# A change to a kernel

A Trainium2 kernel in raw Bass. Each change is traced through the code before it is run; then its result is given, and at the end why.

## The kernel

This version passes the check below. Parts that the changes do not touch are left out, as marked.

~~~python
from contextlib import ExitStack
import concourse.bass as bass
from concourse import mybir
ALU = mybir.AluOpType
ACT = mybir.ActivationFunctionType
AX = mybir.AxisListType.X
F32 = mybir.dt.float32
F16 = mybir.dt.float16
BF16 = mybir.dt.bfloat16
I32 = mybir.dt.int32
P = 128
LO = 2048.0
class Count:
    def __init__(self, eng, sem):
        self.eng, self.sem, self.n, self.base = eng, sem, 0, 0
    def add(self, ins):
        ins.then_inc(self.sem, 1)
        self.n += 1
        return ins
# ... lines 20 to 26 left out
def gnn_kernel(nc, x, dst, edges, We, be, W1, b1, gamma, beta, W2, b2, Wl, bl, Wr, br, Wg, att_s, att_d, bias_g, out):
    N, D = out.shape
    E = dst.shape[0]
    DE = edges.shape[1] - 2
    T = -(-N // P)
# ... lines 32 to 43 left out
    H = att_s.shape[1]
    TP = T * P
# ... lines 46 to 59 left out
    NG = 5
    NT = T // NG
    BANKS = ((0, 3, 2, 4, 5), (1, 0, 3, 2, 4), (5, 1, 0, 3, 2), (4, 5, 1, 0, 2), (3, 4, 5, 1, 2))
# ... lines 63 to 69 stand in the diff
    PART = ((0, 0, 6), (1, 2, 6), (1, 6, 11), (2, 6, 11), (2, 11, 13), (3, 9, 13))
    NODES = ((0, 6), (2, 11), (6, 13), (9, 13))
    WIDE = [(T * (b_ - a_) + 1) // 2 * 2 for a_, b_ in NODES]
    OK = [sum(WIDE[:k]) for k in range(K + 1)]
# ... lines 74 to 80 left out
    GS = H * D + H
# ... lines 82 to 85 left out
    with ExitStack() as ctx:
        def sb(name, shape, dt):
            return ctx.enter_context(nc.sbuf_tensor(name, shape, dt))
        def ps(name, shape, dt=F32):
            return ctx.enter_context(nc.psum_tensor(name, shape, dt))
        def sem(name):
            return ctx.enter_context(nc.semaphore(name))
        C = sb("C", [P, T, TP], F16)
        eaT = sb("eaT", [P, TP], F32)
        spare = sb("spare", [P, NG * P // 2], F32)
        ident = spare[:, P:2 * P]
        ident16 = spare[:, 2 * P:NG * P // 2].bitcast(F16)
        row64 = sb("row64", [S1, 1], F32)
        eps_c = sb("eps_c", [P, 1], F32)
        wts = sb("wts", [P, 6 * D], F32)
# ... lines 101 to 103 left out
        vecs = sb("vecs", [D, 3], F32)
        wlr = wts[0:D, 3 * D:5 * D]
        wlrT = wts[:, 5 * D:6 * D]
        cold = sb("cold", [P, GS + H + 12 * T + 3 * D], F32)
        wg = cold[:, 0:H * D].rearrange("p (h d) -> p h d", h=H)
        wa = cold[:, H * D:GS + H].rearrange("p (e h) -> p e h", e=2)
        nrm = cold[:, GS + H:GS + H + 12 * T].rearrange("p (a t) -> p a t", t=T)
        biases = cold[:, GS + H + 12 * T:].rearrange("p (a d) -> p a d", d=D)
        starts_row = nrm[0:1].rearrange("p a t -> p (a t)")[:, 0:256].bitcast(I32)
        small = sb("small", [P, 64], F32)
        mv = sb("mv", [P, NG, 2], F32)
        onesP = sb("onesP", [P, 1], F32)
        one16 = sb("one16", [P, 1], BF16)
        chk = sb("chk", [P, 3], F32)
        chk1 = sb("chk1", [1, 8], F32)
        flag = sb("flag", [1, 2], I32)
        sd = sb("sd", [P, NG], F32)
        with ExitStack() as built:
# ... lines 122 to 126 left out
            dl16 = bb("dl16", [P, WG, K], F16)
            raw = bb("raw", [P, 2, WG, K, EC], I32)
            iota_p = bb("iota_p", [P, P], F16)
            iota_key = bb("iota_key", [P, OK[K]], F16)
            iota_j = bb("iota_j", [P, W, 2], F16)
# ... lines 132 to 142 left out
            ohp = bb("ohp", [P, SLOTS * U, K, P], F16)
            ohk = bb("ohk", [P, SLOTS * U, OK[K]], F16)
            ohj = bb("ohj", [P, 2, W, NC], F16)
            eahl = bb("eahl", [P, NC, 2 * DE + 1], F16)
            key2 = bb("key2", [P, 2, WG, K, 2], F16)
            pl2 = bb("pl2", [P, 2, WG, K, 2], F16)
        xs = sb("xs", [P, T, D], F32)
        with ExitStack() as layers:
            def lb(name, shape, dt):
                return layers.enter_context(nc.sbuf_tensor(name, shape, dt))
            GH = lb("GH", [P, 2, T, 2 * D], F16)
# ... lines 154 to 161 left out
        F = sb("F", [P, T, 4 * S1], F16)
        FN = sb("FN", [P, T, 2 * S1], F16)
        Mr = sb("Mr", [P, RB, NG * P], F16)
        Nr1 = sb("Nr1", [P, NG * P], F16)
# ... lines 166 to 172 stand in the diff
        rd = sb("rd", [P, NG], F32)
        asad = sb("asad", [P, 2, H, T], F32)
        ex = sb("ex", [P, 4, H, T], F32)
        E2 = ex[:].rearrange("p (a b) h t -> p a b h t", b=2)[:, :, 0]
        Vx1 = sb("Vx1", [P, NT, 2, S1], F32)
        acc = xs
        xT = eaT[:, 0:TP // 2].bitcast(F16)
        VW = 2 * NT * S1
        Vx = (eaT[:, TP // 2:TP // 2 + VW].rearrange("p (t e c) -> p t e c", e=2, t=NT), Vx1[:])
        nadS = (eaT[:, TP // 2 + VW:TP // 2 + VW + NG * P], cold[:, 0:NG * P])
        rest_ = eaT[:, TP // 2 + VW + NG * P:TP]
# ... lines 184 to 186 left out
        own16 = rest_[0:1, H * T + 4 * NG:H * T + 4 * NG + P // 2].bitcast(F16)
        att = z[:].rearrange("p s n c -> p (s n c)")[:, 0:2 * H * D].rearrange("p (e h d) -> p e h d", e=2, h=H)
        wsq = z[:].rearrange("p s n c -> p (s n c)")[:, 2 * H * D:2 * H * D + GS + H]
        w32 = zT[:].rearrange("p s c -> p (s c)")[:, 0:GS + H]
        w16 = zT[:].rearrange("p s c -> p (s c)")[:, 2 * P * 2:2 * P * 2 + (GS + H) // 2].bitcast(F16)
        l16 = zT[:].rearrange("p s c -> p (s c)")[:, 3 * P * 2:3 * P * 2 + (GS + H) // 2].bitcast(F16)
        amax = sb("amax", [P, 2, 2 * H], F32)
        Cs = C[:].rearrange("p t j -> p (t j)")
        place = [0]
        def gb(n, dt):
            a = place[0]
            place[0] += n * (1 if dt == F16 else 2)
            place[0] += place[0] % 2
            v_ = Cs[:, a:a + n * (1 if dt == F16 else 2)]
            return v_ if dt == F16 else v_.bitcast(dt)
        gb(P, F16)
        g_zero = gb(512, F16)
        g_iota = gb(TP, F32)
        g_jid = gb(T, F32)
        g_ohd = gb(TP, F16)
        g_ohs = gb(TP, F16)
        g_oh32 = gb(TP, F32)
        g_raw = gb(DE + 2, I32)
        g_sd = gb(2, F32)
        g_ea = gb(2 * DE + 2, F16)
        g_one = gb(2, F16)
        g_tmp = gb(DE, F32)
        g_rows = gb(2 * D, F16)
        g_tabs = gb(T * GS, F32).rearrange("p (t c) -> p t c", c=GS)
        g_tabd = gb(T * 2 * H, F32).rearrange("p (t c) -> p t c", c=2 * H)
        g_rs = gb(GS, F32)
# ... lines 218 to 225 left out
        g_rhs = gb(S1, F32)
        g_ws = gb(3 * T * H, F32).rearrange("p (a t h) -> p a t h", a=3, h=H)
# ... lines 228 to 233 stand in the diff
        bank = ps("bank", [P, 8, 512])
        pk = [bank[:, i] for i in range(RING)]
# ... lines 236 to 242 stand in the diff
        s_first = sem("s_first")
        s_bound = sem("s_bound")
# ... lines 245 to 283 left out
        def steps(h, b, t):
            return sum(by_act(h_, b_, t_) for h_ in range(H) for b_ in range(NG) for t_ in range(T) if (h_, b_, t_) <= (h, b, t))
        def lines(a_, z_):
            return bass.AP(dst.tensor, dst.offset + a_ * RC * ROW - ROW, [[RC * ROW, z_ - a_], [1, (RC + 1) * ROW]])
# ... lines 288 to 292 left out
        for h_ in range(H):
            for b_ in range(NG):
                for t_ in range(T):
                    if apart(h_, b_, t_):
                        APART[h_, b_, t_] = len(APART)
# ... lines 298 to 308 left out
            return small[:, 48 + 4 * (b % 2):52 + 4 * (b % 2)]
        def pairs_of(t0):
# ... lines 311 to 319 stand in the diff
                for j_ in range(NT):
                    TURN[h_, b_, j_] = (h_ * NG + b_) * NT + j_
        def before(h, b, j):
            mine = TURN[h, b, j]
            same = [n_ for (h_, b_, j_), n_ in TURN.items() if BANKS[b_][j_] == BANKS[b][j] and n_ < mine]
# ... lines 325 to 354 left out
        g_acc = sem("g_acc")
        s_w = sem("s_w")
# ... lines 357 to 363 stand in the diff
        s_gh = sem("s_gh")
        s_agg = sem("s_agg")
# ... lines 366 to 377 left out
        s_weS = sem("s_weS")
        s_mea = sem("s_mea")
# ... lines 380 to 386 stand in the diff
        s_h = sem("s_h")
        s_hT = sem("s_hT")
# ... lines 389 to 398 left out
        s_am = sem("s_am")
        s_A = sem("s_A")
        s_arg = sem("s_arg")
        s_exp = sem("s_exp")
# ... lines 403 to 409 stand in the diff
        s_Mu = sem("s_Mu")
        s_N = sem("s_N")
# ... lines 412 to 414 left out
        s_fin = sem("s_fin")
# ... lines 416 to 421 stand in the diff
        s_xT = sem("s_xT")
# ... lines 423 to 425 left out
        s_vx = sem("s_vx")
# ... lines 427 to 445 left out
        def _(sp):
# ... lines 447 to 467 left out
            for o_, i_ in ((w2[0:D, :], W2),
                           (w2[D:S1, :], b2[None, :]), (wlr[:, 0:D], Wl), (wlr[:, D:2 * D], Wr), (wg[0:D], Wg.rearrange("k (h d) -> k h d", h=H)),
                           (wg[D:P], Wg.rearrange("k (h d) -> k h d", h=H)),
                           (biases[:, 0], bl[None, :].to_broadcast([P, D])), (biases[:, 1], br[None, :].to_broadcast([P, D])),
                           (biases[:, 2], bias_g[None, :].to_broadcast([P, D]))):
# ... lines 473 to 481 left out
            for e, a_ in enumerate((att_s, att_d)):
                sp.dma_start(att[:, e], a_.to_broadcast([P, H, D])).then_inc(s_att, 16)
# ... lines 484 to 493 left out
            def general_hop(kk, par):
                with sp.If(dense == 0):
# ... lines 496 to 498 left out
                    sp.sem_inc(g_pad, 1)
# ... lines 500 to 505 stand in the diff
                sp.wait_ge(g_tabs_r, 1)
# ... lines 507 to 513 left out
                sp.wait_ge(g_tab3, 32)
                with sp.Fori(0, H) as h:
# ... lines 516 to 521 stand in the diff
                if b == NG - 1:
                    sp.dma_start(out[t0 * P:(t0 + FRONT) * P, :].rearrange("(t p) d -> p t d", p=P), acc[:, t0:t0 + FRONT, :]).then_inc(s_out, 16)
# ... lines 524 to 531 left out
        def _(pool):
# ... lines 533 to 545 left out
            pool.tensor_copy(ident16, ident).then_inc(s_cst, 1)
            pool.iota(woff[:], pattern=[[W, WG], [0, K]], base=0, channel_multiplier=0, allow_small_or_imprecise_dtypes=True).then_inc(s_iota, 1)
            pool.memset(C[:, :, NW:TP], 0.0).then_inc(s_iota, 1)
            pool.memset(eaT[0:S1, NW:TP], 0.0).then_inc(s_iota, 1)
# ... lines 550 to 552 left out
            def side(kk, b):
# ... lines 554 to 556 left out
                pool.tensor_tensor(xc[:, b % 2, 0:n, :], xs[:, t0:t0 + n, :], nrm[:, 3, t0:t0 + n, None].to_broadcast([P, n, D]), ALU.mult).then_inc(s_xc, 1)
            pool.wait_ge(s_flag, 1)
            dense = pool.value_load(flag[0:1, 0:1], min_val=0, max_val=1)
            def general_consts(done):
                pool.iota(g_iota, pattern=[[1, TP]], base=0, channel_multiplier=0, allow_small_or_imprecise_dtypes=True).then_inc(done, 1)
# ... lines 562 to 589 left out
            for b, (t0, n) in enumerate(BL):
# ... lines 591 to 597 left out
                pool.tensor_tensor(xc[:, b % 2, 0:n, :], xs[:, t0:t0 + n, :], biases[:, 0:1, :].to_broadcast([P, n, D]), ALU.add).then_inc(s_g, 1)
                pool.wait_ge(s_g, b + 2)
                pool.tensor_tensor(xc[:, b % 2, 0:n, :], xc[:, b % 2, 0:n, :], biases[:, 1:2, :].to_broadcast([P, n, D]), ALU.add).then_inc(s_xc, 1)
            pool.wait_ge(s_am, 1)
# ... lines 602 to 623 left out
        def _(act):
# ... lines 625 to 627 left out
            act.activation(small[0:1, 59:60], onesP[0:1, :], ACT.Copy)
# ... lines 629 to 638 left out
            def positions(i, k):
                par = k % 2
                act.wait_ge(s_ki, i * 2 + (k + 1))
                act.activation(pl2[:, par], ki[:, 1, :, :, None].to_broadcast([P, WG, K, 2]), ACT.Copy).then_inc(s_pl, 1)
            def high_attrs(i, k, u):
                w0, w1_ = HALVES[u]
                act.wait_ge(s_raw[k % 2], i * (16 * WG) + 16 * WG * (k // 2 + 1))
                act.activation(eahl[:, w0 * K:w1_ * K, 0:DE], attrs(k % 2, w0, w1_), ACT.Copy).then_inc(s_hi, 1)
            def low_attrs(i, k, u):
                w0, w1_ = HALVES[u]
                act.wait_ge(s_dif, i * 4 + (k * 2 + u + 1))
                act.activation(eahl[:, w0 * K:w1_ * K, DE:2 * DE], attrs(k % 2, w0, w1_), ACT.Copy, scale=LO).then_inc(s_lo, 1)
            def evict(i, par, w):
                wi = i * (2 * WG) + (par * WG + w)
                act.wait_ge(s_ohused, wi + (AGO + 1))
                act.activation(C[:, :, bass.ds(wi * W, W)], pk[w % RING][:, 0:KEY].rearrange("p (j t) -> p t j", t=T), ACT.Copy).then_inc(s_evict, 1)
            def edge_part(g):
                act.activation(eaT[0:D, bass.ds(g * (WG * W), WG * W)], bank[0:D, 6, 0:WG * W], ACT.Copy).then_inc(s_mev, 1)
            def build_group(i, par, more, before_it=True):
                for w in range(WG):
# ... lines 659 to 671 left out
                    if w == 4 and not before_it:
                        act.wait_ge(s_wet, 1)
                        act.activation(weT[:], bank[0:D, 6, 0:S1], ACT.Copy).then_inc(s_weT, 1)
                    if w == 8 and not before_it:
                        act.wait_ge(s_ew, 1)
                        act.activation(weS[:], bank[0:S1, 6, P:P + D], ACT.Copy).then_inc(s_weS, 1)
                act.activation(eaT[0:S1, bass.ds((i * 2 + par) * (WG * W), WG * W)], pea[par][0:65, 0:WG * W], ACT.Copy).then_inc(s_eaev, 1)
# ... lines 679 to 683 left out
            act.activation(w1[D:P, :], w1[D:P, :], ACT.Copy, scale=1.0 / LO).then_inc(s_wes, 1)
            act.activation(weS[DE:2 * DE, :], weS[DE:2 * DE, :], ACT.Copy, scale=1.0 / LO).then_inc(s_wes, 1)
# ... lines 686 to 692 left out
            def low(kk, b, extra=0):
# ... lines 694 to 704 left out
                act.activation(plo[:, b % 2, 0:n, :], bank[:, b, 0:n * 2 * D].rearrange("p (t c) -> p t c", c=2 * D)[:, :, D:2 * D], ACT.Copy, scale=1.0 / LO).then_inc(s_plo, 1)
# ... lines 706 to 724 left out
            def l1_turned(b):
# ... lines 726 to 729 left out
                act.activation(zT[:, b % 2, 0:n * P], bank[:, b, 0:n * P], ACT.Copy).then_inc(s_at, 1)
# ... lines 731 to 760 left out
            def l2_take(b):
                n = BL[b][1]
                act.wait_ge(s_m7, b + 1)
                act.activation(zT[:, b % 2, 0:n * P], bank[:, 7, 0:n * P], ACT.Copy).then_inc(s_oT, 1)
            def high_x(b):
                t0, n = BL[b]
                act.wait_ge(s_x3, b + 1)
                act.activation(V[:, b % 2, 0:n, :], xs[:, t0:t0 + n, :], ACT.Copy, scale=LO).then_inc(s_xh, 1)
                act.activation(GH[:, 1, t0:t0 + n, 0:D], xs[:, t0:t0 + n, :], ACT.Copy).then_inc(s_xh, 1)
            def turned(b):
                t0, n = BL[b]
                act.wait_ge(s_xt, b + 1)
                act.activation(xT[:, t0 * P:(t0 + n) * P], bank[:, b, 0:n * P], ACT.Copy).then_inc(s_xT, 1)
            def high_f(h, g):
                gi = h * NG + g
                t0 = g * NT
                act.wait_ge(s_vx, gi + 1)
# ... lines 778 to 788 stand in the diff
                if 1 <= b <= NB:
                    l2_take(b - 1)
                if 2 <= b < NB + 2:
                    root(2 * NB + b - 2, BL[b - 2][1])
                if 3 <= b < NB + 3:
                    high_x(b - 3)
# ... lines 795 to 801 stand in the diff
            act.activation(small[0:1, 62:63], onesP[0:1, :], ACT.Sigmoid)
            high_f(0, 0)
            act.wait_ge(s_flag3, 1)
            dense3 = act.value_load(flag[0:1, 1:2], min_val=0, max_val=1)
            with act.If(dense3 == 1):
# ... lines 807 to 811 left out
                        act.activation(r1[:, j], bank[:, BANKS[b][j], 0:2 * S1], ACT.Identity, scale=ex[:, 1, h, t:t + 1]).then_inc(s_c2, 1)
                for h in range(H):
# ... lines 814 to 821 stand in the diff
                                take((blk - 1) // NG, (blk - 1) % NG)
                            if blk == 0 and t in (1, 6, 11, 16):
                                high_f(0, (t + 4) // 5)
                            if blk and b == 0 and t in (9, 16):
# ... lines 826 to 828 left out
                            if by_act(h, b, t):
# ... lines 830 to 833 left out
                                act.activation(Mr[:, mi % RB, :], nadS[blk % 2], ACT.Sigmoid, bias=steep[:, h, t:t + 1], scale=-STEEP / XS).then_inc(s_step, 1)
# ... lines 835 to 840 left out
                for part_, (a_, z_) in enumerate(((0, FRONT), (FRONT, NT))):
                    act.wait_ge(s_var, 3 * NB + part_ + 1)
                    act.activation(sd[:, a_:z_], mv[:, a_:z_, 1], ACT.Sqrt, bias=eps_c[:]).then_inc(s_sd, 1)
# ... lines 844 to 848 left out
            with act.Else():
# ... lines 850 to 858 left out
        def _(v):
# ... lines 860 to 871 left out
            v.tensor_scalar(ident, bound[:, 0:P], wlo[:, 0:1], None, ALU.is_equal).then_inc(s_ident, 1)
# ... lines 873 to 888 left out
            def pairs(ap, n):
                return ap.rearrange("p (n e) -> p n e", e=2)[:, None, :, :].to_broadcast([P, n, ap.shape[1] // 2, 2])
            def along(one_hots, ramp, values):
                n = ramp.shape[1]
                v_ = values.rearrange("p w k -> p (w k)").rearrange("p (m e) -> p m e", e=2)[:, None, :, :].to_broadcast([P, n, NC // 2, 2])
                return v.tensor_tensor(one_hots.rearrange("p n (m e) -> p n m e", e=2), ramp[:, :, None, :].to_broadcast([P, n, NC // 2, 2]), v_, ALU.is_equal)
            def keys(i, k, step):
# ... lines 896 to 906 left out
                else:
                    v.wait_ge(s_kt, i * 2 + (k + 1))
                    c.add(v.scalar_tensor_tensor(key2[:, par], dl16[:, :, :, None].to_broadcast([P, WG, K, 2]), float(T), ki[:, 0, :, :, None].to_broadcast([P, WG, K, 2]), ALU.mult, ALU.add))
# ... lines 910 to 917 left out
            def build_unit(i, par, u):
# ... lines 919 to 922 left out
                for k in range(K):
                    half = WIDE[k] // 2
                    v.tensor_tensor(ohk[:, o:o + n, OK[k]:OK[k + 1]].rearrange("p w (n e) -> p w n e", e=2), pairs(iota_key[:, OK[k]:OK[k + 1]], n),
                                    key2[:, par, w0:w1_, k, None, :].to_broadcast([P, n, half, 2]), ALU.is_equal)
                v.tensor_tensor(ohp[:, o:o + n].rearrange("p w k (n e) -> p (w k) n e", e=2), pairs(iota_p[:], n * K),
                                pl2[:, par, w0:w1_].rearrange("p w k e -> p (w k) e")[:, :, None, :].to_broadcast([P, n * K, P // 2, 2]), ALU.is_equal).then_inc(s_oh, 1)
# ... lines 929 to 964 left out
            def cols(row, t0, n):
                return nrm[:, row, t0:t0 + n, None].to_broadcast([P, n, D])
# ... lines 967 to 1088 left out
            def weights(step):
                if step == 0:
# ... lines 1091 to 1102 left out
                    v.tensor_tensor(wsq[:, H * D:GS + H], wa_, wa_, ALU.mult).then_inc(s_wsq, 1)
                elif step == 1:
                    c.add(v.tensor_scalar(w32[:, 0:H * D], wg.rearrange("p h d -> p (h d)"), XS, None, ALU.mult))
                    c.add(v.tensor_scalar(w32[:, H * D:GS + H], wa.rearrange("p e h -> p (e h)"), XS, None, ALU.mult))
# ... lines 1107 to 1110 left out
                    c.add(v.tensor_scalar(whl[:, 0, :], w16, part[:, 0:1], None, ALU.mult))
                    c.here()
# ... lines 1113 to 1123 stand in the diff
                l0_block(0, b, 1)
                if 1 <= b <= 4:
# ... lines 1126 to 1224 left out
            for b in range(NB + 3):
                if b < NB:
# ... lines 1227 to 1231 left out
                    own = bass.AP(C[:].tensor, C[:].offset + t0 * (TP + P), [list(C[:].ap[0]), [TP + P, n], [1, P]])
                    v.tensor_tensor(own, own, ident16[:, None, :].to_broadcast([P, n, P]), ALU.add).then_inc(s_self, 1)
# ... lines 1234 to 1244 left out
            v.wait_ge(s_asad, 1)
            c.add(v.tensor_copy(asad[:].rearrange("p e h t -> p (e h) t"), pas.rearrange("p (t e) -> p e t", e=2 * H)))
# ... lines 1247 to 1252 stand in the diff
            v.wait_ge(s_A, 1)
            Ab = amax[:, 1, 0:H, None].to_broadcast([P, H, T])
            c.add(v.tensor_tensor(ex[:, 0], asad[:, 0], Ab, ALU.subtract))
            c.add(v.tensor_tensor(ex[:, 1], asad[:, 1], Ab, ALU.add))
# ... lines 1257 to 1265 left out
            v.tensor_tensor(gd, gd, mx.rearrange("p h t -> p (h t)")[:, None, :].to_broadcast([P, 2, H * T]), ALU.subtract).then_inc(s_arg, 1)
# ... lines 1267 to 1277 left out
            def scaled(h, g):
# ... lines 1279 to 1281 left out
                if gi >= 2:
                    v.wait_ge(s_F, gi - 1)
# ... lines 1284 to 1289 stand in the diff
            with v.If(dense3 == 1):
                def low_f(h, g):
# ... lines 1292 to 1302 left out
                def post(h, b):
# ... lines 1304 to 1311 left out
                    c.add(v.tensor_tensor(q[:, :, 0:D], q[:, :, 0:D], rd[:, :, None].to_broadcast([P, NT, D]), ALU.mult))
# ... lines 1313 to 1344 left out
                def complement(h, b, t):
                    ni = APART[h, b, t]
                    v.wait_ge(s_M, unit(h, b, t) + 1)
# ... lines 1348 to 1353 left out
                for h in range(H):
                    for b in range(NG):
                        blk = h * NG + b
                        for t in range(T):
                            mi = unit(h, b, t)
                            if t == 4 and blk:
                                evicted((blk - 1) // NG, (blk - 1) % NG)
                            if t == 5 and blk:
                                post((blk - 1) // NG, (blk - 1) % NG)
                            if blk == 0:
# ... lines 1364 to 1379 left out
                            if h == 0 and b == 0 and t == 14:
                                c.add(v.tensor_tensor(acc[:], acc[:], biases[:, 2:3, :].to_broadcast([P, T, D]), ALU.add))
                            if h == H - 1 and b >= 1 and t in (8, 10, 12, 14, 16, 18):
                                final(b - 1, (t - 8) // 2)
                            if by_act(h, b, t):
# ... lines 1385 to 1391 stand in the diff
                                        v.wait_ge(s_N, APART[unit_of(mi - RB)] + 1)
                                v.scalar_tensor_tensor(Mr[:, mi % RB, :], nadS[blk % 2], asad[:, 0, h, t:t + 1], C[:, t, b * NT * P:(b + 1) * NT * P], ALU.is_lt, ALU.mult).then_inc(s_M, 1)
# ... lines 1394 to 1399 left out
                def joined(a_, z_):
                    v.wait_ge(s_ring, TURN[H - 1, NG - 1, z_ - 1] + 1)
                    c.add(v.scalar_tensor_tensor(q[:, a_:z_], r1[:, a_:z_, S1:2 * S1], 1.0 / LO, r1[:, a_:z_, 0:S1], ALU.mult, ALU.add))
                    c.here()
                    c.add(v.tensor_scalar(rd[:, a_:z_], q[:, a_:z_, D], 1e-16 * XS, float(H), ALU.add, ALU.mult))
                def shares(a_, z_):
                    c.here()
                    c.add(v.reciprocal(rd[:, a_:z_], rd[:, a_:z_]))
                def added(a_, z_):
                    c.here()
                    for j in range(a_, z_):
                        t = (NG - 1) * NT + j
                        c.add(v.scalar_tensor_tensor(acc[:, t, :], q[:, j, 0:D], rd[:, j:j + 1], acc[:, t, :], ALU.mult, ALU.add))
                def moments(a_, z_):
                    c.here()
                    for j in range(a_, z_):
                        c.add(v.bn_stats(small[:, 6 * j:6 * j + 6], acc[:, (NG - 1) * NT + j, :]))
                    c.here()
                    for j in range(a_, z_):
                        last = v.bn_aggr(mv[:, j, :], small[:, 6 * j:6 * j + 6])
                        if j < z_ - 1:
                            c.add(last)
                    last.then_inc(s_var, 1)
                def inverse(a_, z_, m):
                    v.wait_ge(s_var, m)
                    v.wait_ge(s_sd, m)
                    c.add(v.reciprocal(small[:, 32 + a_:32 + z_], sd[:, a_:z_]))
# ... lines 1427 to 1446 left out
            with v.Else():
                v.wait_ge(g_cst3, 5)
                v.wait_ge(s_nads, 1)
                v.wait_ge(s_fhi, 1)
                x_ = Count(v, g_vX)
                for t in range(T):
# ... lines 1453 to 1455 left out
                    x_.add(v.tensor_copy(asad[:].rearrange("p e h t -> p (e h) t")[:, :, t], bank[:, t % 2, H * D:GS + H]))
                    v.tensor_copy(g_tabs[:, t, 0:H * D], bank[:, t % 2, 0:H * D]).then_inc(g_xwt, 1)
                x_.here()
                x_.add(v.tensor_copy(g_nm, asad[:, 0].rearrange("p h t -> p t h")))
                x_.add(v.tensor_copy(g_tabd[:, :, H:2 * H], asad[:, 1].rearrange("p h t -> p t h")))
                v.wait_ge(g_xwt, T)
                v.tensor_copy(g_tabs[:, :, H * D:GS], asad[:, 0].rearrange("p h t -> p t h")).then_inc(g_tabs_r, 1)
                x_.here()
                with v.Fori(0, GC) as ch:
# ... lines 1465 to 1471 left out
                    with v.Fori(0, T) as t:
# ... lines 1473 to 1475 left out
                        v.tensor_tensor(g_val, g_R, g_pen[:, None, :].to_broadcast([P, H, GE]), ALU.add).then_inc(g_vM, 1)
# ... lines 1477 to 1485 left out
                y_.add(v.tensor_tensor(g_ws[:, 1], g_tabs[:, :, H * D:GS], ad_, ALU.add))
# ... lines 1487 to 1492 left out
                y_.add(v.tensor_tensor(acc[:], acc[:], biases[:, 2:3, :].to_broadcast([P, T, D]), ALU.add))
# ... lines 1494 to 1497 left out
                with v.Fori(0, H) as h:
                    with v.Fori(0, GC) as ch:
# ... lines 1500 to 1505 left out
                        v.tensor_tensor(g_w[0:GE, 0:H], g_rs[0:GE, H * D:GS], g_rd[0:GE, H:2 * H], ALU.add).then_inc(g_vT, 1)
# ... lines 1507 to 1518 left out
                    for q_ in range(4):
                        a_, z_ = 7 * q_, min(7 * q_ + 7, T)
                        v.tensor_copy(g_num[:, a_:z_, :], bank[:, q_, 0:(z_ - a_) * S1].rearrange("p (t c) -> p t c", c=S1)).then_inc(g_acc, 1)
                    w_ = g_ws[:, 2, :, bass.ds(h, 1)]
                    v.tensor_tensor(g_t2, g_tabs[:, :, bass.ds(h * D, D)], w_.to_broadcast([P, T, D]), ALU.mult).then_inc(g_acc, 1)
# ... lines 1524 to 1531 left out
                    v.tensor_tensor(g_num[:, :, 0:D], g_num[:, :, 0:D], g_t2[:, :, 0:1].to_broadcast([P, T, D]), ALU.mult).then_inc(g_acc, 1)
# ... lines 1533 to 1541 left out
        def _(pe):
            pe.sem_inc(s_ohused, AGO)
            pe.sem_inc(s_mev, 1)
            def begin(b):
                pe.wait_ge(s_cnt, 2 * b + 2)
                pe.wait_ge(s_ident, 1)
                pe.matmul(bank[0:1, b, 0:P], cnt[:, b:b + 1], ident, start=True, stop=False)
                pe.matmul(bank[0:1, b, 0:P], cnt[:, 2 + b:3 + b], ident, start=False, stop=True).then_inc(s_start, 1)
# ... lines 1550 to 1569 left out
            def window(i, par, w, first):
# ... lines 1571 to 1578 left out
                for q_, (k, j0, j1) in enumerate(PART):
                    a_ = OK[k] + T * (j0 - NODES[k][0])
                    pe.matmul(pk[r][:, T * j0:T * j1], ohp[:, o, k], ohk[:, o, a_:a_ + T * (j1 - j0)], start=q_ == 0, stop=q_ == len(PART) - 1)
# ... lines 1582 to 1586 left out
                if w == 0:
                    pe.matmul(pea[par][0:65, 0:3 * (TP - NW)].rearrange("p (a j) -> p a j", a=3), ident16[:, 0:65], C[:, 0:3, NW:TP], start=True, stop=False)
# ... lines 1589 to 1595 left out
            for par in range(2):
                pe.wait_ge(s_ohj, par + 1)
                for w in range(WG):
# ... lines 1599 to 1601 left out
                    if not par and w == 3:
                        pe.wait_ge(s_wes, 2)
                        pe.matmul(bank[0:D, 6, 0:S1], weS[:], ident[0:S1, 0:S1], start=True, stop=True).then_inc(s_wet, 1)
# ... lines 1605 to 1633 left out
            def zeros(banks, cols_, start, sem_=None):
                for b_ in banks:
                    last = pe.matmul(bank[:, b_, 0:cols_], g_zero[0:1, 0:P], g_zero[0:1, 0:cols_], start=start, stop=not start)
# ... lines 1637 to 1661 left out
            def hop(kk, par, which, after=None):
                with pe.If(dense == 1):
                    dense_hop(kk, par, after)
                with pe.Else():
# ... lines 1666 to 1698 left out
            def products(b, par, a_, z_):
                t0, n = BL[b]
                for jj in range(n):
                    for t in range(a_, z_):
# ... lines 1703 to 1705 left out
            def turned(b, par, a_, z_):
                t0, n = BL[b]
                for t in range(a_, z_):
                    last = pe.matmul(bank[:, b, 0:n * P], GH[:, par, t, :], C[:, t, t0 * P:(t0 + n) * P], start=t == 0, stop=False)
                if z_ == T:
# ... lines 1711 to 1724 left out
            def dense_hop(kk, par, after):
                for b, (t0, n) in enumerate(BL):
                    pe.wait_ge(s_free, kk * NB + (b + 1))
                    if isinstance(kk, int) and kk == 0 and b == 0:
                        for s_, (a_, m_) in enumerate(BL):
                            pe.wait_ge(s_gh, s_ + 1)
                            for jj in range(n):
                                for t in range(a_, a_ + m_):
# ... lines 1733 to 1773 left out
            def squares(b):
                if b == 3:
                    pe.wait_ge(s_wsq, 1)
                    pe.matmul(bank[0:1, 7, 0:GS + H], onesP[0:D, :], wsq[0:D, :], start=True, stop=False)
                    pe.matmul(bank[:, 7, 3 * P:3 * P + D], wlr[:], ident[0:D, 0:D], start=False, stop=True).then_inc(s_wsqs, 1)
# ... lines 1779 to 1795 left out
            def l2_turn(b):
# ... lines 1797 to 1801 left out
                for j in range(n):
                    last = pe.matmul(bank[:, 7, j * P:(j + 1) * P], z[:, b % 2, j, :], ident, start=j == 0, stop=j == n - 1)
                last.then_inc(s_m7, 1)
            def l2_down(b):
                n = BL[b][1]
                pe.wait_ge(s_oT, b + 1)
                for j in range(n):
                    last = pe.matmul(bank[:, b, j * D:(j + 1) * D], zT[:, b % 2, j * P:(j + 1) * P], wlrT[:], start=j == 0, stop=j == n - 1)
# ... lines 1810 to 1824 left out
            def scores(b):
                t0, n = BL[b]
                pe.wait_ge(s_xT, b + 1)
                for t in range(t0, t0 + n):
# ... lines 1829 to 1848 stand in the diff
            l3_turn(NB - 4)
            l2_down(NB - 1)
            l3_turn(NB - 3)
            pe.wait_ge(s_whl, 1)
# ... lines 1853 to 1865 stand in the diff
                def plain(k, t_, t, start):
# ... lines 1867 to 1873 stand in the diff
                        t0 = b * NT
                        blk = h * NG + b
                        ahead = T if b else EARLY if h else 0
# ... lines 1877 to 1882 stand in the diff
                            dense_t = [t for t in range(ahead) if not apart(h, b, t)]
                            for t in dense_t:
                                plain(BANKS[b][j], t0 + j, t, t == dense_t[0])
                            for t in sooner(h, b) if j == 0 else ():
                                mi = unit(h, b, t)
                                pe.wait_ge(s_M, mi + 1)
# ... lines 1889 to 1894 left out
                        for t in range(T - LATE if last_block else T):
                            mi = unit(h, b, t)
# ... lines 1897 to 1909 stand in the diff
                                        pe.wait_ge(s_ring, before(h, b, j))
# ... lines 1911 to 1920 stand in the diff
                                if apart(h, b, t):
                                    last = masked(k, mi, j, t, 0, 2 * S1, t == 0 and j >= lead)
# ... lines 1923 to 1937 left out
                        if last_block:
                            for j in range(NT):
                                for t in range(T - LATE, T):
                                    if j == 0:
                                        pe.wait_ge(s_M, unit(h, b, t) + 1)
# ... lines 1943 to 1946 left out
            with pe.Else():
                pe.wait_ge(s_nads, 1)
                pe.wait_ge(s_vx, 1)
                for t in range(T):
                    if t >= 2:
                        pe.wait_ge(g_xwt, t - 1)
                    pe.matmul(bank[0:D, 2 + t % 2, 0:P], xs[:, t, :], ident, start=True, stop=True).then_inc(g_xt, 1)
                    pe.wait_ge(g_xtc, t + 1)
                    pe.matmul(bank[:, t % 2, 0:H * D], eaT[0:D, t * P:(t + 1) * P], wg[0:D].rearrange("k h d -> k (h d)"), start=True, stop=False)
                    pe.matmul(bank[:, t % 2, H * D:GS + H], eaT[0:D, t * P:(t + 1) * P], wa[0:D].rearrange("k e h -> k (e h)"), start=False, stop=True).then_inc(g_xw, 1)
# ... lines 1957 to 1960 left out
                with pe.Fori(0, GC) as ch:
                    pe.wait_ge(g_gaths, ch * 16 + 16)
                    pe.wait_ge(g_R_r, ch + 1)
                    for h in range(H):
                        pe.matmul(bank[:, 0, h * GE:(h + 1) * GE], g_rs[0:GE, H * D + h:H * D + h + 1].to_broadcast([GE, P]), ident[0:GE, 0:GE], start=h == 0, stop=h == H - 1)
                    pe.matmul(bank[:, 1, 0:GE], g_sd[0:GE, 1:2].to_broadcast([GE, P]), ident[0:GE, 0:GE], start=True, stop=True).then_inc(g_Rp, 1)
# ... lines 1967 to 1981 left out
def kernel(**inputs):
# ... lines 1983 to 1994 left out
    after = _np.zeros((512, packed["edges"].shape[1]), packed["edges"].dtype)
# ... lines 1996 to 1998 left out
    for name, a in packed.items():
        arrays[f"in_{name}_dram"] = a
        args.append(nc.dram_tensor(f"in_{name}_dram", a.shape, _mybir.dt.from_np(a.dtype), kind="ExternalInput").ap())
    for i, (shape, dtype) in enumerate(_OUTS):
        dt = _mybir.dt.from_np(_np.dtype(dtype))
        args.append(nc.dram_tensor(f"out_{i}_dram", shape, dt, kind="ExternalOutput").ap())
# ... lines 2005 to 2008 left out
~~~

## The check

Each version is built for the chip and then run in the instruction-level simulator with its race detector on. The run must end, and the outputs must be finite and agree with the reference within bounds. A version can fail by a data race, a semaphore race, a deadlock, NaN or inf, wrong values, a read of memory that it has not written, or a refusal by the build. The simulator fills memory that was never written with NaN and refuses most reads of bytes that still belong to an earlier tile.

## Change 1, to the kernel above

~~~diff
--- before.py
+++ after.py
@@ -63,7 +63,6 @@
     EARLY = 15
     LATE = 5
     FRONT = 3
-    NADS = 17
     SEED = float(0x5F3759DF)
     RING = 3
     SLOTS = 2
@@ -166,7 +165,9 @@
         Nr = (Nr1[:], spare[:].bitcast(F16))
         r1 = sb("r1", [P, NG, 2 * S1], F32)
         whl = sb("whl", [P, 2, GS + H], F16)
-        nad_w = sb("nad_w", [P, H, 2, P], F16)
+        nad_w = sb("nad_w", [P, 2, P], F16)
+        minus_d = sb("minus_d", [P, H, T], F32)
+        minus_row = sb("minus_row", [H * T, P], F32)
         part = sb("part", [P, 2], F32)
         wmax = sb("wmax", [1, 1], F32)
         q = wts[:, 0:NG * S1].rearrange("p (n c) -> p n c", c=S1)
@@ -228,6 +229,7 @@
         g_num = gb(T * S1, F32).rearrange("p (t c) -> p t c", c=S1)
         g_t2 = gb(T * D, F32).rearrange("p (t c) -> p t c", c=D)
         assert place[0] <= T * TP
+        minus_dram = nc.dram_tensor("minus_dram", (H, TP), F32).ap()
         gh_d = nc.dram_tensor("gh_d", (TP, 2 * D), F16).ap()
         ts_d = nc.dram_tensor("ts_d", (TP, GS), F32).ap()
         td_d = nc.dram_tensor("td_d", (TP, 2 * H), F32).ap()
@@ -236,7 +238,6 @@
         pdeg = bank[:, 3]
         pea = [bank[:, 4 + i] for i in range(2)]
         pf = bank[:, 6:8].rearrange("p a b -> p (a b)")
-        pnad = pf[:, 0:NG * P]
         pxw = pf[:, NG * P:NG * P + NT * S1].rearrange("p (t c) -> p t c", c=S1)
         pas = bank[:, 0, 0:2 * H * T]
         pnad0 = bank[:, 2:4].rearrange("p a b -> p (a b)")[:, 0:NG * P]
@@ -311,9 +312,6 @@
             return F[:, t0:t0 + NT, :].rearrange("p t (e l c) -> p (t e) l c", e=2, l=2)
         def unit(h, b, t):
             return (h * NG + b) * T + t
-        def scaled_by(blk):
-            h, b = blk // NG, blk % NG
-            return h * NG + (NG if b < NG - 2 else NG + 2 if h < H - 1 and b == NG - 2 else NG + 3 if h < H - 1 else NG)
         TURN = {}
         for h_ in range(H):
             for b_ in range(NG):
@@ -357,7 +355,6 @@
         s_x = sem("s_x")
         s_cst = sem("s_cst")
         s_t7 = sem("s_t7")
-        s_t7r = sem("s_t7r")
         s_dmax = sem("s_dmax")
         s_dsq = sem("s_dsq")
         s_nrm = sem("s_nrm")
@@ -380,7 +377,6 @@
         s_mev = sem("s_mev")
         g_mea = sem("g_mea")
         g_mev = sem("g_mev")
-        s_wmax = sem("s_wmax")
         s_weT = sem("s_weT")
         s_at = sem("s_at")
         s_oT = sem("s_oT")
@@ -403,7 +399,6 @@
         s_xw = sem("s_xw")
         s_step = sem("s_step")
         s_F = sem("s_F")
-        s_S = sem("s_S")
         s_post = sem("s_post")
         s_nad = sem("s_nad")
         s_M = sem("s_M")
@@ -416,6 +411,9 @@
         s_end = sem("s_end")
         s_xt = sem("s_xt")
         s_nads = sem("s_nads")
+        s_minusrow = sem("s_minusrow")
+        s_rowsout = sem("s_rowsout")
+        s_nadl = sem("s_nadl")
         s_whl = sem("s_whl")
         s_xh = sem("s_xh")
         s_xl = sem("s_xl")
@@ -500,6 +498,8 @@
                     chunks(kk + 1)
             for kk in range(13):
                 general_hop(kk, kk % 2)
+            sp.wait_ge(s_minusrow, 1)
+            sp.dma_start(minus_dram.rearrange("h (t p) -> (h t) p", p=P), minus_row[:]).then_inc(s_rowsout, 16)
             sp.wait_ge(s_flag3, 1)
             dense3 = sp.value_load(flag[0:1, 1:2], min_val=0, max_val=1)
             with sp.If(dense3 == 0):
@@ -516,6 +516,15 @@
                     with sp.Fori(0, GC) as ch:
                         sp.wait_ge(g_done3, h * GC + (ch + (GC + 1)))
                         sp.dma_start(g_raw[0:GE, :], edges[bass.ds(ch * GE, GE), :]).then_inc(g_load3, 16)
+            with sp.Else():
+                sp.wait_ge(s_rowsout, 16)
+                for blk in range(1, H * NG):
+                    if blk >= 2:
+                        sp.wait_ge(s_M, (blk - 1) * T)
+                    else:
+                        sp.wait_ge(s_whl, 1)
+                    b_ = blk % NG
+                    sp.dma_start(nadS[blk % 2], minus_dram[blk // NG:blk // NG + 1, b_ * NG * P:(b_ + 1) * NG * P].to_broadcast([P, NG * P])).then_inc(s_nadl, 16)
             for b in range(NG):
                 t0 = b * NT
                 sp.wait_ge(s_fin, b + 1)
@@ -778,11 +787,9 @@
                 if h:
                     act.wait_ge(s_Mu, unit(h - 1, NG - 1, t0 + NT - 1) + 1)
                 act.activation(pairs_of(t0)[:, :, 0, :], Vx[gi % 2].rearrange("p t e c -> p (t e) c"), ACT.Copy, scale=1.0 / LO).then_inc(s_fhi, 1)
-            def copy_nad(blk, from_):
-                act.wait_ge(s_nad, blk + 1)
-                if blk >= 2:
-                    act.wait_ge(s_M, (blk - 1) * T)
-                act.activation(nadS[blk % 2], from_, ACT.Copy).then_inc(s_nads, 1)
+            def copy_nad():
+                act.wait_ge(s_nad, 1)
+                act.activation(nadS[0], pnad0, ACT.Copy).then_inc(s_nads, 1)
             for b in range(NB + 4):
                 if b < NB:
                     low(12, b)
@@ -795,7 +802,7 @@
                 if b >= 4:
                     turned(b - 4)
                 if b == 8:
-                    copy_nad(0, pnad0)
+                    copy_nad()
             act.activation(small[0:1, 61:62], onesP[0:1, :], ACT.Exp)
             act.wait_ge(s_arg, 1)
             act.activation(ex[:], ex[:], ACT.Exp, scale=1.0 / XS).then_inc(s_exp, 1)
@@ -814,8 +821,9 @@
                     for b in range(NG):
                         blk = h * NG + b
                         if blk:
-                            copy_nad(blk, pnad)
-                        act.wait_ge(s_nads, blk + 1)
+                            act.wait_ge(s_nadl, 16 * blk)
+                        else:
+                            act.wait_ge(s_nads, 1)
                         for t in range(T):
                             mi = unit(h, b, t)
                             if t == 4 and blk:
@@ -1113,11 +1121,11 @@
                     c.add(v.tensor_scalar(whl[:, 1, :], l16, part[:, 1:2], None, ALU.mult))
                 elif step == 2:
                     c.here()
-                    v.tensor_scalar(nad_w[:], whl[:, :, GS:GS + H].rearrange("p a h -> p h a")[:, :, :, None].to_broadcast([P, H, 2, P]), -1.0, None, ALU.mult).then_inc(s_whl, 1)
+                    v.tensor_scalar(nad_w[:], whl[:, :, GS:GS + 1].to_broadcast([P, 2, P]), -1.0, None, ALU.mult).then_inc(s_whl, 1)
                 else:
                     v.wait_ge(s_wsqs, 1)
                     c.add(v.tensor_reduce(wmax[:], bank[0:1, 7, 0:GS + H], AX, ALU.max))
-                    v.tensor_copy(wlrT[:], bank[:, 7, 3 * P:3 * P + D]).then_inc(s_wmax, 1)
+                    c.add(v.tensor_copy(wlrT[:], bank[:, 7, 3 * P:3 * P + D]))
             v.sem_inc(s_xcu, 2)
             general_hop(0)
             for b in range(NB):
@@ -1247,6 +1255,7 @@
             c.here()
             c.add(v.tensor_reduce(amax[:, 0, 0:H], asad[:, 0], AX, ALU.max))
             c.add(v.tensor_reduce(amax[:, 0, H:2 * H], asad[:, 0], AX, ALU.min))
+            c.add(v.tensor_scalar(minus_d[:], asad[:, 1], -1.0, None, ALU.mult))
             c.here()
             v.tensor_scalar(amax[:, 0, H:2 * H], amax[:, 0, H:2 * H], -1.0, None, ALU.mult).then_inc(s_am, 1)
             c.add(v.tensor_scalar(steep[:], asad[:, 0], STEEP / XS, None, ALU.mult))
@@ -1284,6 +1293,8 @@
                 v.tensor_tensor(Vx[gi % 2], pxw[:, :, None, :].to_broadcast([P, NT, 2, S1]),
                                 E2[:, :, h, t0:t0 + NT].rearrange("p e t -> p t e")[:, :, :, None].to_broadcast([P, NT, 2, S1]), ALU.mult).then_inc(s_vx, 1)
             scaled(0, 0)
+            v.wait_ge(s_nad, 2)
+            v.tensor_copy(minus_row[:], bank[0:H * T, 1, 0:P]).then_inc(s_minusrow, 1)
             v.wait_ge(s_flag3, 1)
             dense3 = v.value_load(flag[0:1, 1:2], min_val=0, max_val=1)
             main, c = c, Count(v, s_v3)
@@ -1385,7 +1396,10 @@
                                 v.wait_ge(s_step, steps(h, b, t))
                                 v.tensor_tensor(Mr[:, mi % RB, :], Mr[:, mi % RB, :], C[:, t, b * NT * P:(b + 1) * NT * P], ALU.mult).then_inc(s_M, 1)
                             else:
-                                v.wait_ge(s_nads, blk + 1)
+                                if blk:
+                                    v.wait_ge(s_nadl, 16 * blk)
+                                else:
+                                    v.wait_ge(s_nads, 1)
                                 if mi >= RB:
                                     v.wait_ge(s_Mu, mi - RB + 1)
                                     if unit_of(mi - RB) in APART:
@@ -1829,20 +1843,19 @@
                     for e in range(2):
                         last = pe.matmul(pas[:, t * 2 * H:(t + 1) * 2 * H], xT[:, t * P:(t + 1) * P], whl[:, e, H * D:GS + H], start=t == 0 and e == 0, stop=t == T - 1 and e == 1)
                 return last
-            def xw(h, g, blk):
+            def xw(h, g):
                 gi = h * NG + g
                 if gi:
                     pe.wait_ge(s_vx, gi)
-                    pe.wait_ge(s_nads, blk + 1)
                 pe.matmul(pxw[:, :, D], own16, own16[:, 0:NT], start=True, stop=False)
                 for j in range(NT):
                     for e in range(2):
                         last = pe.matmul(pxw[:, j, 0:D], xT[:, (g * NT + j) * P:(g * NT + j + 1) * P], whl[:, e, h * D:(h + 1) * D], start=False, stop=j == NT - 1 and e == 1)
                 last.then_inc(s_xw, 1)
-            def nad(h, b, into):
+            def nad():
                 for a_, z_ in ((0, 4 * P), (4 * P, NG * P)):
                     for e in range(2):
-                        last = pe.matmul(into[:, a_:z_], nad_w[:, h, e, :], xT[:, b * NT * P + a_:b * NT * P + z_], start=e == 0, stop=e == 1)
+                        last = pe.matmul(pnad0[:, a_:z_], nad_w[:, e, :], xT[:, a_:z_], start=e == 0, stop=e == 1)
                 last.then_inc(s_nad, 1)
             l2_turn(NB - 1)
             l2_down(NB - 2)
@@ -1853,13 +1866,15 @@
             pe.wait_ge(s_own, 1)
             for b in range(4):
                 scores(b)
-            nad(0, 0, pnad0)
-            xw(0, 0, 0)
+            nad()
+            xw(0, 0)
             l3_turn(NB - 2)
             l3_turn(NB - 1)
             for b in range(4, NB):
                 last = scores(b)
             last.then_inc(s_asad, 1)
+            pe.wait_ge(s_am, 1)
+            pe.matmul(bank[0:H * T, 1, 0:P], minus_d[:].rearrange("p h t -> p (h t)"), ident, start=True, stop=True).then_inc(s_nad, 1)
             pe.wait_ge(s_flag3, 1)
             dense3 = pe.value_load(flag[0:1, 1:2], min_val=0, max_val=1)
             with pe.If(dense3 == 1):
@@ -1867,7 +1882,7 @@
                     pe.matmul(bank[:, k, 2 * S1:4 * S1], C[:, t, t_ * P:(t_ + 1) * P], FN[:, t, :], start=start, stop=False)
                 def masked(k, mi, j, t, a_, z_, start):
                     return pe.matmul(bank[:, k, a_:z_], Mr[:, mi % RB, j * P:(j + 1) * P], F[:, t, a_:z_], start=start, stop=t == T - 1)
-                xw(0, 1, 0)
+                xw(0, 1)
                 pe.wait_ge(s_self, NB)
                 for h in range(H):
                     for b in range(NG):
@@ -1877,6 +1892,8 @@
                         lead = 2 if blk else 0
                         if b == 0 and h:
                             pe.wait_ge(s_F, blk + 3)
+                        if blk == 1:
+                            pe.wait_ge(s_minusrow, 1)
                         for j in range(lead):
                             if before(h, b, j):
                                 pe.wait_ge(s_ring, before(h, b, j))
@@ -1897,13 +1914,13 @@
                             if b == 0 and t >= ahead and t % NT == 0:
                                 pe.wait_ge(s_F, blk + t // NT + 1)
                             if blk == 0 and t in (2, 6, 10):
-                                xw(0, 2 + t // 4, blk)
+                                xw(0, 2 + t // 4)
                             elif blk and b == 0 and t in (1, 8):
-                                xw(h, 3 + t // 8, blk)
+                                xw(h, 3 + t // 8)
                             elif h < H - 1 and b == NG - 2 and t in (2, 10):
-                                xw(h + 1, t // 10, blk)
+                                xw(h + 1, t // 10)
                             elif h < H - 1 and b == NG - 1 and t == 1:
-                                xw(h + 1, 2, blk)
+                                xw(h + 1, 2)
                             if t == 0:
                                 for j in range(lead, NT):
                                     if before(h, b, j):
@@ -1911,10 +1928,6 @@
                             elif not apart(h, b, t):
                                 for j in range(0 if t >= ahead else lead, NT):
                                     plain(BANKS[b][j], t0 + j, t, False)
-                            if t == NADS and (h, b) != (H - 1, NG - 1):
-                                pe.wait_ge(s_nads, blk + 1)
-                                pe.wait_ge(s_vx, scaled_by(blk))
-                                nad(h + (b + 1) // NG, (b + 1) % NG, pnad)
                             pe.wait_ge(s_M, mi + 1)
                             for j in range(1 if t in sooner(h, b) else 0, NT):
                                 k = BANKS[b][j]
~~~

### Trace

1. Diff in order.
   - `NADS` goes.
   - `nad_w` shrinks to `[P, 2, P]`; `minus_d` `[P,H,T]` and `minus_row` `[H*T,P]` arrive in SBUF.
   - `minus_dram` `(H,TP)` arrives in DRAM.
   - `pnad` (banks 6-7), `scaled_by`, `s_t7r`, `s_wmax` and `s_S` go; `s_minusrow`, `s_rowsout` and `s_nadl` come.
   - SP: one DMA of `minus_row` to DRAM, then one broadcast DMA per block 1..H*NG-1 into `nadS[blk % 2]`, each adding 16 to `s_nadl`.
   - ACT: `copy_nad()` handles block 0 only; later blocks wait `s_nadl`.
   - DVE: `nad_w` for head 0, `wlrT` copy counted in `c`, `minus_d`, `minus_row` copied from bank 1, new waits before the comparison.
   - PE: `xw` loses its `s_nads` wait; `nad()` runs once; a transpose into bank 1 waits `s_am`; block 1 waits `s_minusrow`; the mid-block `nad` goes.

2. Shapes. `nadS` is NG*P wide and meets `C[:, t, b*NT*P:(b+1)*NT*P]`, so NT = NG = 5 and T = 25. H is not printed; the output `bank[0:H*T, 1, 0:P]` needs H ≤ 5, and H = 4 would give 100 partitions. The transpose takes lhsT `minus_d` `[P, H*T]` and rhs `ident` `[P,P]`, both F32, so row h*T+t, column p receives `-asad[p,1,h,t]`. The view `"h (t p) -> (h t) p"` puts it at node t*P+p. A block's slice `b_*640:(b_+1)*640` is then the right one. Values agree with the old product, since `asad[:,1]` comes from the same `whl[GS:GS+H]` columns. PSUM is read by DVE, which is legal, and the DMA reads SBUF only.

3. Does `s_am` cover `minus_d`? The order is `c.add(... minus_d ...)`, then `c.here()`, then the negation with `.then_inc(s_am, 1)`. If `here()` waits for counted work, as its other uses show, yes. `asad` itself is settled by the earlier `c.here()`.

4. Can the chain lock? PE: `last.then_inc(s_asad,1)`, then `s_am` 1, then the matmul raising `s_nad` to 2. DVE waits `s_asad`, raises `s_am`, later runs `scaled(0,0)`, whose `xw(0,0)` PE issued earlier, then waits `s_nad` 2. SP waits `s_minusrow` before `s_flag3`. Nothing PE needs before the matmul comes from behind DVE's wait, so no cycle appears.

5. Bank 1: who touched it before? ACT's `turned(1)` read is covered by `scores(1)` waiting `s_xT` 2. Who writes it next? Block 0 uses `BANKS[0] = (0,3,2,4,5)`, without bank 1. Block 1 starts with bank 1, and `if blk == 1: pe.wait_ge(s_minusrow, 1)` stands before its lead matmuls. Closed. `ident` lies in `spare`, which is also `Nr[1]`, but `complement` runs on DVE after the `minus_row` copy has waited for the matmul.

6. The removed wait in `xw`. `xw(0,1)` used to hold PE until `s_nads` 1, meaning ACT had finished reading `pnad0` in banks 2-3, which block 0 writes. What holds it now? It waits `s_vx` 1 from `scaled(0,0)`, which reads `ex`; ACT writes `ex` by Exp after issuing `copy_nad()`. The Trainium skill's ScalarE queue is strict FIFO, and the kernel already leans on the last instruction of an engine signalling for earlier ones (the `ohk` products before `s_oh`). The wait on `s_exp` is on a left-out line; the printed data path supports the order. Bank 7 keeps `s_vx` between `pxw` writes, and ACT no longer reads banks 6-7 for nad.

7. `nadS[1]` is `cold[:, 0:640]`, over `wg`, `wa`, `nrm` and part of `biases`. Is the first DMA too early? It needs `s_rowsout`, which needs `s_minusrow`, after `s_am`, after all scores, after every final `xs` block. The pool additions with `biases[:,0]` and `[:,1]` and the norm products feed those `xs`. `biases[:,2]`, read later for `acc`, starts at GS+H+12T+2D = 692 for H = 4, D = 64, beyond 640. Closed.

8. `nadS` reuse: the DMA for block blk waits `s_M >= (blk-1)*T`, so every mask through block blk-2 is done. ACT's Sigmoid reads precede the DVE multiplications raising `s_M`. The slot's bytes are safe.

9. Can `s_nadl` be met by the wrong increments? All DMAs use one semaphore, and SP never waits on it. Block 1's DMA: issued after `s_rowsout` 16. Block 2's: `s_M >= 25`. Those 25 masks belong to block 0 and use `nadS[0]` from `copy_nad()`; none waits for block 1's DMA. So DMA 2 may be issued with DMA 1 still in flight, while ACT stands at `s_nadl >= 16`.

10. Middle trip: block 3's DMA waits `s_M >= 50`, so block 1's masks are done and DMA 1 has landed, but DMA 2 need not have. The wait `s_nadl >= 32` can then be filled by parts of DMA 2 and DMA 3. Last trip, blk = H*NG-1: the condition names block blk-2's masks, leaving DMA blk-1 unordered with it. Does the shared SP queue close this? The Trainium skill, on DMA, states that completion is not FIFO per issuing engine and that two DMAs in flight sharing a semaphore can satisfy a wait before the first has landed; it asks for one semaphore per in-flight slot. The unchanged code splits `s_raw[k % 2]` by parity, while `s_nadl` is single though `nadS` has two slots. The suspicion stands.

11. Weighing. The transpose, banks, overlays and lock order close on printed lines or on hidden waits. The open fault is step 9: with no edge between DMA 1's completion and DMA 2's issue, the wait for 16 can be met by either's increments. That depends on ordering, not on actual timing, although block 0's long run makes DMA 1 normally land first. The forecast is that the race detector reports a semaphore race on `s_nadl`; the lesser alternative is that it treats the single queue as ordered and the version passes.

Verdict before the run: it fails with a semaphore race (chance of passing: 27 in 100).

### Result

The version failed with a semaphore race.

~~~text
SemaphoreRace: SP (I-840) increments semaphore 227:s_nadl from 16 to 32 and is not ordered after Activation (I-2476)'s wait for it >= 16, which can be met by SP (I-838) (incremented it to 16) and also by this update: on hardware the wait may pass after either.
~~~

## Trying a fix

Step 9 found it: I-838 is block 1's DMA, I-840 block 2's, and I-2476 ACT's wait for 16. SP must wait for the earlier DMA's full count before issuing the next, which orders every shared increment, including those of step 10.

~~~diff
--- before.py
+++ after.py
@@ -522,4 +522,5 @@
                     if blk >= 2:
                         sp.wait_ge(s_M, (blk - 1) * T)
+                        sp.wait_ge(s_nadl, 16 * (blk - 1))
                     else:
                         sp.wait_ge(s_whl, 1)
~~~

Each DMA on `s_nadl` is issued only after all increments counted by the waits for earlier blocks, so no later one can fill them. The new wait depends only on DMAs already issued, so it adds no cycle, and it needs no new semaphore or space. What remains is a fault hidden behind the first, in the reuse of `cold`, the removed `s_nads` waits or the values; block 0's completed masks make an early one less likely. Chance of passing: 83 in 100.

The patched version passed the check.

The run confirms that one printed wait on SP clears the race; the patched version was not run on a chip. It cures the fault and keeps the whole change. It gives up the overlap of one `nadS` load with the next. "SP must wait" is too strong: a semaphore for each of the two `nadS` slots, as step 10 recalls, is another place to mend.

## Why change 1 failed

An increment that a wait did not count is safe when it is ordered after the wait, or after the increments that the wait counted. The message asks for the first. That one queue supplies neither rests on the Trainium skill on DMA, which step 10 cites.

Before the change, ACT raised `s_nads` by 1 for each block's copy, one engine's compute instructions in program order, so no later copy could fill an earlier count.

A chip could be harmed: masks of block 1 could read stale bytes of `nadS[1]` where both loads are in flight. How often is not known.

The trace in hindsight. The forecast before the first run was right, and step 9 decided it.

Step 10 is false in "block 1's masks are done and DMA 1 has landed": with the shared semaphore, block 1's wait for 16 can be filled partly by DMA 2, so finished masks do not prove that DMA 1 landed. Its further conclusion about block 3 stands. Step 8 is false in "The slot's bytes are safe" for the same reason: before the patch, finished masks of block blk-2 did not prove that the load into that slot had landed, so DMA 3 could be issued while DMA 1 was still writing `nadS[1]`.

The result settles the doubt of step 11: the checker does not take the single SP queue as ordering completions. Step 6 rested on the left-out `s_exp` wait. Steps 2 and 7 took sizes that are not printed: H = 4 as an example, and D = 64. The patched version keeps those lines unchanged.

To carry over. When a change feeds alternating buffer slots by DMA and counts them on one semaphore, check whether the next DMA's issue condition implies that the previous DMA has landed or that its wait has passed; if it only implies this for the one two before, give each slot its own semaphore or make the issuing engine wait for the previous full count.
